# Final feed-forward stage: first matmul batched over pairs of node tiles, with re-cut PSUM use and per-block signalling

A Trainium2 kernel in raw Bass, reviewed for correctness before it was run.

## The reference

~~~python
import numpy as np
import jax
import jax.numpy as jnp
def _softmax(x, axis=-1):
    return jax.nn.softmax(x, axis=axis)
def _gelu(x):
    return jax.nn.gelu(x, approximate=True)
def _silu(x):
    return jax.nn.silu(x)
def _sigmoid(x):
    return jax.nn.sigmoid(x)
def _layernorm(x, axis=-1, eps=1e-05):
    m = jnp.mean(x, axis=axis, keepdims=True)
    v = jnp.var(x, axis=axis, keepdims=True)
    return (x - m) / jnp.sqrt(v + eps)
def _scatter_add(tgt, idx, src, axis=0):
    return tgt.at[idx].add(src)
def _segment_sum(src, seg, n):
    return jax.ops.segment_sum(src, seg, n)
kernel_name = 'mk_gps_d1_gnn_r8_c353ad'
def setup_inputs(seed: int=0):
    np.random.seed(seed)
    _w = jnp.asarray
    def _rec_inputs():
        import jax
        import jax.numpy as jnp
        _gk = jax.random.key(seed)
        x = -0.0001126 + 1 * jax.random.normal(jax.random.fold_in(_gk, 1), (1250, 768), jnp.float32)
        _s = jax.random.randint(jax.random.fold_in(_gk, 2), (20000,), 0, 1250, jnp.int32)
        _d = jax.random.randint(jax.random.fold_in(_gk, 3), (20000,), 0, 1250, jnp.int32)
        _loop = jnp.arange(1250, dtype=jnp.int32)
        src = jnp.concatenate([_s, _d, _loop])
        dst = jnp.concatenate([_d, _s, _loop])
        _o = jnp.argsort(dst, stable=True)
        src = src[_o]
        dst = dst[_o]
        return (x, src, dst)
    x, src, dst = _rec_inputs()
    def _L0_gnn_setup():
        import jax, jax.numpy as jnp
        import numpy as np
        N, E, DM, H, L = (1250, 20000, 768, 8, 2)
        HD = DM // H
        LN_EPS = 1e-05
        SLOPE = 0.2
        def layer_norm(x, w, b):
            mu = jnp.mean(x, axis=-1, keepdims=True)
            var = jnp.mean(jnp.square(x - mu), axis=-1, keepdims=True)
            return (x - mu) * jax.lax.rsqrt(var + LN_EPS) * w + b
        def gatv2_layer(x, Ws, bs, Wd, bd, attn, src, dst):
            hs = (x @ Ws + bs).reshape(N, H, HD)
            hd = (x @ Wd + bd).reshape(N, H, HD)
            hs_e = hs[src]
            e = jax.nn.leaky_relu(hs_e + hd[dst], SLOPE)
            logits = jnp.einsum('ehd,hd->eh', e, attn)
            m = jax.ops.segment_max(logits, dst, num_segments=N)
            ex = jnp.exp(logits - m[dst])
            s = jax.ops.segment_sum(ex, dst, num_segments=N)
            alpha = ex / s[dst]
            out = jax.ops.segment_sum(alpha[..., None] * hs_e, dst, num_segments=N)
            return jax.nn.elu(out).reshape(N, DM)
        key = jax.random.key(seed)
        ks = jax.random.split(key, 12)
        xav = 1.0 / np.sqrt(DM)
        return {'x': jax.random.normal(ks[0], (N, DM), jnp.float32), 'Wsrc': jax.random.uniform(ks[1], (L, DM, DM), jnp.float32, -xav, xav), 'bsrc': jnp.zeros((L, DM), jnp.float32), 'Wdst': jax.random.uniform(ks[2], (L, DM, DM), jnp.float32, -xav, xav), 'bdst': jnp.zeros((L, DM), jnp.float32), 'attn': jax.random.normal(ks[3], (L, H, HD), jnp.float32) * (1.0 / np.sqrt(HD)), 'ln_w': jnp.ones((L, DM), jnp.float32), 'ln_b': jnp.zeros((L, DM), jnp.float32), 'on_w': jnp.ones((DM,), jnp.float32), 'on_b': jnp.zeros((DM,), jnp.float32), 'src': jax.random.randint(ks[4], (E,), 0, N, jnp.int32), 'dst': jax.random.randint(ks[5], (E,), 0, N, jnp.int32)}
    _L0_gnn_all = _L0_gnn_setup()
    _L0_gnn_in = {k: v for k, v in _L0_gnn_all.items() if k in ('Wsrc', 'bsrc', 'Wdst', 'bdst', 'attn', 'ln_w', 'ln_b', 'on_w', 'on_b')}
    del _L0_gnn_all
    def _L0_mix_setup():
        import jax, jax.numpy as jnp
        import numpy as np
        H = 12
        D = 64
        EPS = 1e-06
        def _phi(x):
            return jnp.where(x > 0, x + 1.0, jnp.exp(x))
        key = jax.random.key(seed)
        k1, k2, k3 = jax.random.split(key, 3)
        B, N, C = (4, 1024, 768)
        x = jax.random.normal(k1, (B, N, C), dtype=jnp.float32)
        W_qkv = jax.random.normal(k2, (C, 3 * C), dtype=jnp.float32) * C ** (-0.5)
        b_qkv = jnp.zeros((3 * C,), dtype=jnp.float32)
        W_out = jax.random.normal(k3, (C, C), dtype=jnp.float32) * C ** (-0.5)
        b_out = jnp.zeros((C,), dtype=jnp.float32)
        return {'x': x, 'W_qkv': W_qkv, 'b_qkv': b_qkv, 'W_out': W_out, 'b_out': b_out}
    _L0_mix_all = _L0_mix_setup()
    _L0_mix_in = {k: v for k, v in _L0_mix_all.items() if k in ('W_qkv', 'b_qkv', 'W_out', 'b_out')}
    del _L0_mix_all
    def _L0_ffn_setup():
        import jax, jax.numpy as jnp
        import numpy as np
        B, S, D_IN, D_HID, D_OUT = (32, 512, 768, 384, 768)
        key = jax.random.key(seed)
        k1, k2, k3, k4 = jax.random.split(key, 4)
        init_k = float(np.sqrt(1.0 / D_IN))
        init_k2 = float(np.sqrt(1.0 / D_HID))
        x = jax.random.normal(k1, (B, S, D_IN), dtype=jnp.float32)
        in_weight = jax.random.uniform(k2, (D_HID, D_IN), dtype=jnp.float32, minval=-init_k, maxval=init_k)
        in_bias = jax.random.uniform(k3, (D_HID,), dtype=jnp.float32, minval=-init_k, maxval=init_k)
        out_weight = jax.random.uniform(k4, (D_HID, D_OUT), dtype=jnp.float32, minval=-init_k2, maxval=init_k2)
        return {'x': x, 'in_weight': in_weight, 'in_bias': in_bias, 'out_weight': out_weight}
    _L0_ffn_all = _L0_ffn_setup()
    _L0_ffn_in = {k: v for k, v in _L0_ffn_all.items() if k in ('in_weight', 'in_bias', 'out_weight')}
    del _L0_ffn_all
    return {'x': x, 'src': src, 'dst': dst, 'L0_gnn_Wsrc': _L0_gnn_in['Wsrc'], 'L0_gnn_bsrc': _L0_gnn_in['bsrc'], 'L0_gnn_Wdst': _L0_gnn_in['Wdst'], 'L0_gnn_bdst': _L0_gnn_in['bdst'], 'L0_gnn_attn': _L0_gnn_in['attn'], 'L0_gnn_ln_w': _L0_gnn_in['ln_w'], 'L0_gnn_ln_b': _L0_gnn_in['ln_b'], 'L0_gnn_on_w': _L0_gnn_in['on_w'], 'L0_gnn_on_b': _L0_gnn_in['on_b'], 'L0_mix_W_qkv': _L0_mix_in['W_qkv'], 'L0_mix_b_qkv': _L0_mix_in['b_qkv'], 'L0_mix_W_out': _L0_mix_in['W_out'], 'L0_mix_b_out': _L0_mix_in['b_out'], 'L0_ffn_in_weight': _L0_ffn_in['in_weight'], 'L0_ffn_in_bias': _L0_ffn_in['in_bias'], 'L0_ffn_out_weight': _L0_ffn_in['out_weight']}
def reference(x, src, dst, L0_gnn_Wsrc, L0_gnn_bsrc, L0_gnn_Wdst, L0_gnn_bdst, L0_gnn_attn, L0_gnn_ln_w, L0_gnn_ln_b, L0_gnn_on_w, L0_gnn_on_b, L0_mix_W_qkv, L0_mix_b_qkv, L0_mix_W_out, L0_mix_b_out, L0_ffn_in_weight, L0_ffn_in_bias, L0_ffn_out_weight):
    import jax
    import jax.numpy as jnp
    def _L0_gnn_ref(x, Wsrc, bsrc, Wdst, bdst, attn, ln_w, ln_b, on_w, on_b, src, dst):
        import jax, jax.numpy as jnp
        import numpy as np
        N, E, DM, H, L = (1250, 20000, 768, 8, 2)
        HD = DM // H
        LN_EPS = 1e-05
        SLOPE = 0.2
        def layer_norm(x, w, b):
            mu = jnp.mean(x, axis=-1, keepdims=True)
            var = jnp.mean(jnp.square(x - mu), axis=-1, keepdims=True)
            return (x - mu) * jax.lax.rsqrt(var + LN_EPS) * w + b
        def gatv2_layer(x, Ws, bs, Wd, bd, attn, src, dst):
            hs = (x @ Ws + bs).reshape(N, H, HD)
            hd = (x @ Wd + bd).reshape(N, H, HD)
            hs_e = hs[src]
            e = jax.nn.leaky_relu(hs_e + hd[dst], SLOPE)
            logits = jnp.einsum('ehd,hd->eh', e, attn)
            m = jax.ops.segment_max(logits, dst, num_segments=N)
            ex = jnp.exp(logits - m[dst])
            s = jax.ops.segment_sum(ex, dst, num_segments=N)
            alpha = ex / s[dst]
            out = jax.ops.segment_sum(alpha[..., None] * hs_e, dst, num_segments=N)
            return jax.nn.elu(out).reshape(N, DM)
        h = x
        for l in range(L):
            h_new = gatv2_layer(h, Wsrc[l], bsrc[l], Wdst[l], bdst[l], attn[l], src, dst)
            h = layer_norm(h_new + h, ln_w[l], ln_b[l])
        return layer_norm(h, on_w, on_b)
    def _L0_mix_ref(x, W_qkv, b_qkv, W_out, b_out):
        import jax, jax.numpy as jnp
        import numpy as np
        H = 12
        D = 64
        EPS = 1e-06
        def _phi(x):
            return jnp.where(x > 0, x + 1.0, jnp.exp(x))
        B, N, C = x.shape
        qkv = x @ W_qkv + b_qkv
        qkv = qkv.reshape(B, N, 3, H, D).transpose(2, 0, 3, 1, 4)
        q, k, v = (qkv[0], qkv[1], qkv[2])
        qf = _phi(q)
        kf = _phi(k)
        kv = jnp.einsum('bhnd,bhne->bhde', kf.astype(jnp.float32), v.astype(jnp.float32)).astype(v.dtype)
        y_num = jnp.einsum('bhnd,bhde->bhne', qf, kv)
        z = kf.astype(jnp.float32).sum(axis=2)
        y_den = jnp.einsum('bhnd,bhd->bhn', qf, z.astype(qf.dtype))
        y_den = jnp.maximum(y_den[..., None], EPS)
        y = (y_num / y_den).transpose(0, 2, 1, 3).reshape(B, N, C)
        return y @ W_out + b_out
    def _L0_ffn_ref(x, in_weight, in_bias, out_weight):
        import jax, jax.numpy as jnp
        import numpy as np
        B, S, D_IN, D_HID, D_OUT = (32, 512, 768, 384, 768)
        lead = x.shape[:-1]
        xt = x.reshape(-1, in_weight.shape[1])
        h = jax.nn.gelu(jnp.einsum('td,hd->th', xt, in_weight) + in_bias, approximate=False)
        out = jnp.einsum('th,ho->to', h, out_weight)
        return out.reshape(*lead, out_weight.shape[1])
    xn = _layernorm(x, axis=-1)
    x = x + _L0_gnn_ref(xn, L0_gnn_Wsrc, L0_gnn_bsrc, L0_gnn_Wdst, L0_gnn_bdst, L0_gnn_attn, L0_gnn_ln_w, L0_gnn_ln_b, L0_gnn_on_w, L0_gnn_on_b, src, dst) + _L0_mix_ref(xn[None], L0_mix_W_qkv, L0_mix_b_qkv, L0_mix_W_out, L0_mix_b_out)[0]
    x = x + _L0_ffn_ref(_layernorm(x, axis=-1)[None], L0_ffn_in_weight, L0_ffn_in_bias, L0_ffn_out_weight)[0]
    return x
_drawn_inputs = setup_inputs
def setup_inputs(seed=0):
    import zlib
    import numpy as np
    out = dict(_drawn_inputs(seed))
    spreads = {'L0_gnn_bsrc': (0.0, 0.1),
     'L0_gnn_bdst': (0.0, 0.8),
     'L0_gnn_ln_w': (1.0, 0.2),
     'L0_gnn_ln_b': (0.0, 0.1),
     'L0_gnn_on_w': (1.0, 0.2),
     'L0_gnn_on_b': (0.0, 0.1),
     'L0_mix_b_qkv': (0.0, 0.1),
     'L0_mix_b_out': (0.0, 0.1)}
    factors = {'L0_gnn_Wdst': 4.868, 'L0_mix_W_qkv': 3.93, 'L0_ffn_in_bias': 8.0}
    for name, (base, spread) in spreads.items():
        noise = np.random.default_rng([zlib.crc32(name.encode()), seed]).standard_normal(out[name].shape)
        drawn = base * np.exp(spread * noise) if base else spread * noise
        out[name] = jnp.asarray(drawn.astype(out[name].dtype))
    for name, factor in factors.items():
        out[name] = (out[name] * factor).astype(out[name].dtype)
    return out
~~~

## The kernel before

This version passed the check below.

Parts that the change does not touch are left out, as marked.

~~~python
from contextlib import ExitStack, contextmanager
import concourse.bass as bass
from concourse import mybir
F32, BF16, I32 = mybir.dt.float32, mybir.dt.bfloat16, mybir.dt.int32
ALU, ACT, AX = mybir.AluOpType, mybir.ActivationFunctionType, mybir.AxisListType
P = 128
N, D, E = 1250, 768, 41250
LAYERS, H = 2, 8
HD = D // H
NT = -(-N // P)
FULL = N // P
LAST = N - FULL * P
KC = D // P
HALF = D // 2
HK = P // H
HW = HD + 1
QUAD = 4
HX = HD + QUAD
TX = H * HX
HM = 4
HH = H // HM
G = 4
ME = G * P
TILE_BITS = 7
UNROLL = 4
S = 32
QS = P // S
QS_BITS = 2
NS = NT * QS
TILES = (E + NS * (P - 1)) // P
NM = -(-TILES // G)
COLS = -(-NM * G // P)
SLOTS = COLS * P
NMX = SLOTS // G
SPLIT = 3
SP_ROWS = SPLIT * S
THIRD, THIRD_BITS = 171, 9
BANK = 512
FAR = 1e30
TINY = 1e-30
SLOPE = 0.2
LN_EPS = 1e-5
MIX_EPS = 1e-6
MIX_D = 64
PAIRS = D // P
HID = 384
HC = HID // P
EP, ER = 125, E // 125
RAW = -(-E // ME) * ME
# ... lines 50 to 57 left out
def allocator(nc, ctx):
    def sb(name, shape, dtype=F32):
        return ctx.enter_context(nc.sbuf_tensor(name, shape, dtype))
    return sb
@contextmanager
def signals(nc, names):
    with ExitStack() as ctx:
        sems = [ctx.enter_context(nc.semaphore(name)) for name in names]
# ... lines 66 to 71 left out
def kept_signals(nc, ctx, worn, names):
    sems = [ctx.enter_context(nc.semaphore(name)) for name in names]
# ... lines 74 to 79 left out
ROOT_SEED, ROOT_STEPS = float(0x5f3759df), 3
class Norm:
    SIGNALS = ["stats_done", "order", "applied"]
# ... lines 83 to 135 left out
def sort_edges(src, dst, nc, iota_p, src_pad, dst_pad, unsorted, src_raw, dst_raw, **_):
    C = RAW // ME
    with nc.If(nc.values_load(unsorted[0:1, 0:1], min_val=0, max_val=E) > 0):
        with ExitStack() as ctx:
# ... lines 140 to 149 left out
            ps = ctx.enter_context(nc.psum_tensor("so_ps", [P, G], F32))
# ... lines 151 to 153 left out
            scattered = nc.alloc_semaphore("so_scattered")
            COUNT_STEPS, PLACE_STEPS = NT + 2, 5 * NT + 1
            with nc.Block() as block:
# ... lines 157 to 191 left out
                def _(act):
                    with act.Fori(0, C) as c:
                        act.wait_ge(placed, c + 1)
                        act.wait_ge(place_seen, c + 1)
                        act.activation(place[:], ps[:], ACT.Copy).then_inc(place_ready, 1)
                @block.tensor
                def _(pe):
# ... lines 199 to 246 left out
LATE = 1
EARLY = NT - LATE
def persistent(nc, sb):
    def dram(name, shape, dtype=F32):
        return nc.dram_tensor(name, shape, dtype).ap()
# ... lines 252 to 284 left out
BANKS = 4
SCANS = 4
ADDS = 2 * G
EXPS = 1 + G
TAIL = 3
JOINED, ALONE = ((0, 1), (2, 3)), (4, 5)
LOOPS = (NM - TAIL) // UNROLL
# ... lines 292 to 294 left out
def places_of(nc, engine, places, m, macros, count=NS):
    return nc.values_load_multi_w_load_instructions(places[0:1, bass.ds(m * G, macros * G)], engines=(engine,), min_val=0, max_val=count - 1,
                                                    skip_runtime_bounds_check_because="a count of the blocks before the last one, or a spare one")[1]
def macro(i, k):
    return i * UNROLL + k, k % UNROLL, i + k // UNROLL
AT_SIGNALS = ("cleared", "index_ready", "index_seen", "place_ready", "turned_done", "bent", "heads_done", "scanned", "raised", "dropped",
              "turned_back", "weights_ready", "lined_ready", "spread_ready", "totalled", "added", "firsts", "merge_ready", "merged",
              "merge_seen", "joined", "linear_ready")
def attend_signals(nc):
    return [nc.alloc_semaphore("at_" + s) for s in (*AT_SIGNALS, *(f"{s}{b}" for s in ("local_loaded", "flags_loaded", "gathered") for b in range(UNROLL)))]
class Ahead:
    def __init__(self, nc, sb):
        self.room = sb("ah_room", [P, 2 * G * TX])
        self.w_src, self.w_loaded = self.room[:, 0:KC * D].rearrange("p (c n) -> p c n", c=KC), nc.alloc_semaphore("ah_w_loaded")
# ... lines 309 to 314 left out
def attend(layer, ahead, sums, table, local_rows, run_flags, src_index, dst_local, first_dst, still_first, block_of, sum_of,
           iota_row, split_of, ident, head_rows, quarter_mask, dst_rows, sems, nc, **_):
    with ExitStack() as ctx:
        def sb(name, shape, dtype=F32):
            return ctx.enter_context(nc.sbuf_tensor(f"{name}_{layer}", shape, dtype))
        def psum(name):
            return ctx.enter_context(nc.psum_tensor(f"{name}_{layer}", [P, BANK], F32))
# ... lines 322 to 337 left out
        scaled = [[spread[:].rearrange("p j h d -> p (j h d)")[:, (j * HH + k) * HW:(j * HH + k + 1) * HW] for k in range(HH)] for j in range(G - 1)]
        turned = [psum(f"at_turned{c}") for c in range(BANKS)]
        heads = psum("at_heads")
        back = psum("at_back")
# ... lines 342 to 352 left out
        with nc.Block() as block:
# ... lines 354 to 396 left out
            def _(act):
                def bend(m, b, c, first=False):
                    if not first:
                        act.wait_ge(heads_done, m)
                    act.wait_ge(turned_done, m * KC + (c + 1))
                    act.activation(relu[c][:], turned[chunk(b, c)][:], ACT.Relu, scale=attn_size[:, c:c + 1]).then_inc(bent, 1)
                def drops(m, b):
                    act.wait_ge(scanned, m * SCANS + (SCANS + 2))
                    act.activation(rise[:], left[(b + 1) % 2][:, P - 1:P], ACT.Identity, bias=right[:, 0:1], scale=-1.0).then_inc(raised, 1)
                    act.wait_ge(raised, m + 2)
                    act.activation(drop[:], quarter_mask[:, 0], ACT.Relu, scale=rise[:]).then_inc(dropped, 1)
# ... lines 408 to 444 left out
            def _(pe):
                def turn_chunk(m, b, round, at, c):
# ... lines 447 to 450 left out
                    for j in range(G):
                        into = turned[chunk(b, c)][:, j * P:(j + 1) * P]
                        pe.matmul(into, dst_rows[0:SP_ROWS, bass.ds(at[j], 1), c * P:(c + 1) * P].rearrange("p o d -> p (o d)"),
                                  place[b][:, j * P:(j + 1) * P], start=True, stop=False)
# ... lines 455 to 640 left out
PARTS = ((0, 1), (1, 2), (3, 3), (6, 4))
W_KV = 2 * D
CUT = -(-NT * P // 3)
CUTS = [(at, min(CUT, NT * P - at)) for at in range(0, NT * P, CUT)]
# ... lines 645 to 695 left out
def load_and_mix(keep, lists, first_ps, turn_bias, query_products, query_exp, take_query, bias_turned, x, src, dst, W_qkv, b_qkv, nodes_t, kv, wq, q_bias, wq_loaded, q_bias_loaded, nc, nodes, ident, iota_p, node_of, split_of, iota_row,
                 row_valid, head_mask, head_rows, quarter_mask, src_pad, dst_pad, unsorted, **_):
    with ExitStack() as ctx:
# ... lines 699 to 709 left out
        shift = sb("mx_shift", [P, NT])
        turned = first_ps[:].rearrange("p b n -> p (b n)")
        key_ps = ctx.enter_context(nc.psum_tensor("mx_key_ps", [P, 2, BANK], F32))
        value_ps = ctx.enter_context(nc.psum_tensor("mx_value_ps", [P, 2, BANK], F32))
        kv_ps = ctx.enter_context(nc.psum_tensor("mx_kv_ps", [P, 2, BANK], F32))
# ... lines 715 to 726 left out
        with nc.Block() as block:
# ... lines 728 to 768 left out
            def _(act):
                def normalize(g):
                    first, n = PARTS[g]
                    act.wait_ge(scaled, g + 1)
                    for t in range(first, first + n):
                        act.activation(nodes[:, t, :], nodes[:, t, :], ACT.Identity, bias=shift[:, t:t + 1],
                                       scale=norms[g].rstd[:, t - first:t - first + 1]).then_inc(node_ready, 1)
                def copy_turned(t):
                    act.wait_ge(turned_done, t + 1)
                    act.activation(nodes_t[:, :, t * P:(t + 1) * P], turned[:, 0:D].rearrange("p (c n) -> p c n", c=KC), ACT.Copy).then_inc(turned_copied, 1)
                def key_exp(t):
                    act.wait_ge(low_ready, t + 1)
# ... lines 781 to 803 left out
            def _(pe):
                def turn(t):
# ... lines 806 to 808 left out
                    for c in range(KC):
                        last = pe.transpose(turned[:, c * P:(c + 1) * P], nodes[:, t, c * P:(c + 1) * P], ident[:])
                    last.then_inc(turned_done, 1)
                def product(t, s, ps, taken, done):
# ... lines 813 to 950 left out
ROWS = 4
def mix_queries_out_and_index(keep, lists, first_ps, room, query, query_products, query_exp, take_query, q_done, q_ready, ahead, Wsrc, W_qkv, kv, wq, wq_loaded, out_loads, x, dst, w_out, out_bias, offset, out_loaded, mixed_t, x_mix, late_mixed, nc, ident, iota_p, node_of, split_of, iota_row, src_index,
                      dst_local, first_dst, still_first, block_of, sum_of, src_pad, dst_pad, local_rows, global_rows, run_flags, block_list, **_):
    with ExitStack() as ctx:
# ... lines 955 to 972 left out
        banks = ctx.enter_context(nc.psum_tensor("mx_banks", [P, 6, BANK], F32))
# ... lines 974 to 977 left out
        CH = len(CUTS)
        STEPS = PAIRS * CH
# ... lines 980 to 984 left out
        gathered = nc.alloc_semaphore("ix_gathered")
# ... lines 986 to 1207 left out
def mix(keep, ahead, sums, Wsrc, x, src, dst, W_qkv, b_qkv, W_out, b_out, on_b, k):
    nc = k["nc"]
    with ExitStack() as ctx:
# ... lines 1211 to 1214 left out
        first_ps = ctx.enter_context(nc.psum_tensor("mx_first_ps", [P, 2, BANK], F32))
# ... lines 1216 to 1231 left out
        def query_exp(act, k):
            f, size = k // len(CUTS), CUTS[k % len(CUTS)][1]
            act.wait_ge(q_done, k + 1)
            if k > 1:
                act.wait_ge(q_ready, k - 1)
            act.activation(low[k % 2][:, 0:size], first_ps[:, k % 2, 0:size], ACT.Relu, bias=minus_bias[:, f:f + 1], scale=-1.0).then_inc(q_low, 1)
            act.wait_ge(q_low, k + 1)
            act.activation(low[k % 2][:, 0:size], low[k % 2][:, 0:size], ACT.Exp, scale=-1.0).then_inc(q_exp, 1)
# ... lines 1240 to 1255 left out
class RowNorms:
    def __init__(self, nc, sb, name, parts, kinds):
        self.exponent, self.order, self.rooted = sb(name + "_exponent", [P, kinds * max(n for _, n in parts)]), nc.alloc_semaphore(name + "_order"), nc.alloc_semaphore(name + "_rooted")
# ... lines 1259 to 1289 left out
class Settle:
    def __init__(self, nc, sb, psum, name, layer, sums, nodes, ident, ln_w, ln_b, norms, spare_ps=None, spared=0):
# ... lines 1292 to 1300 left out
        (self.loaded, self.moved, self.order, self.averaged, self.below, self.exp_done, self.lifted, self.settled, self.centred, self.squared,
         self.shrunk, self.finished) = (nc.alloc_semaphore(f"{name}_{s}") for s in (
# ... lines 1303 to 1349 left out
    def square(self, act, t):
        act.wait_ge(self.centred, t + 1)
        if t:
            act.wait_ge(self.squared, t)
        act.activation(self.junk[:], self.nodes[:, t, :], ACT.Square, bias=self.norms.centre_of(t), accum_out=self.norms.spread_of(t)).then_inc(self.squared, 1)
    def shrink(self, dve, t):
        dve.wait_ge(self.squared, t + 1)
# ... lines 1357 to 1362 left out
TURN_PARTS = ((0, 1), (1, 2), (3, 2), (5, 2), (7, 2), (9, 1))
TURNS = len(TURN_PARTS)
MOVED_FIRST = sum(TURN_PARTS[1])
# ... lines 1366 to 1370 left out
def turnover(layer, ahead, Wsrc, bsrc, Wdst, bdst, attn, ln_w, ln_b, sums, dst_rows, worn, index_ready, place_ready, local_loaded, gathered, nc, ident, split_of, local_rows, nodes, table, head_mask,
             src_index, run_flags, global_rows, **_):
    with ExitStack() as ctx:
        sb = allocator(nc, ctx)
        name = f"pr{layer}"
        room = sums[:].rearrange("p s d -> p (s d)")[:, 0:KC * D]
        w_src, bias = ahead.w_src, [sb(f"{name}_b{s}", [P, D]) for s in range(2)]
        if layer:
            w_dst = room.rearrange("p (c n) -> p c n", c=KC)
            slots = dst_rows[:].rearrange("p s d -> p (s d)").bitcast(F32).rearrange("p (q t c n) -> p q t c n", q=QS, t=NT, n=P)
            node_t = [slots[:, 0:2, t] for t in range(NT)]
        else:
            w_dst = sb(name + "_w_dst", [P, KC, D])[:]
            node_t = [turned_nodes(sums)[:, :, t * P:(t + 1) * P].rearrange("p (q c) n -> p q c n", q=2) for t in range(NT)]
        attn_lin, prod = sb(name + "_attn_lin", [P, D]), sb(name + "_prod", [P, D])
        src_row = [ahead.room[:, KC * D + b * TX:KC * D + (b + 1) * TX] for b in range(2)]
        parts = [sb(f"{name}_parts{b}", [P, SPLIT, D], BF16) for b in range(2)]
        turned = ctx.enter_context(nc.psum_tensor(name + "_turned", [P, 2 * BANK], F32))
        ps = [ctx.enter_context(nc.psum_tensor(f"{name}_ps{b}", [P, 2, BANK], F32)) for b in range(2)]
        moved_ps = ctx.enter_context(nc.psum_tensor(name + "_moved_ps", [P, 2, BANK], F32))
        (dst_w_loaded, attn_loaded, attn_ready, bias_loaded, turned_done, node_t_ready, product_done, product_taken, row_ready, order,
         split_ready, split_done, ones_made) = (nc.alloc_semaphore(f"{name}_{s}") for s in (
             "dst_w_loaded", "attn_loaded", "attn_ready", "bias_loaded", "turned_done", "node_t_ready", "product_done",
             "product_taken", "row_ready", "order", "split_ready", "split_done", "ones_made"))
        row_stored, parts_moved = ([nc.alloc_semaphore(f"{name}_{s}{b}") for b in range(2)] for s in ("row_stored", "parts_moved"))
        settle = Settle(nc, sb, moved_ps, f"se{layer}", layer - 1, sums, nodes, ident, ln_w, ln_b, RowNorms(nc, sb, name + "_norms", TURN_PARTS, 1), ps[1], 3) if layer else None
        dst_row = settle.junk if layer else sb(name + "_dst_row", [P, D])
        attn_rows_loaded, attn_turned, ends_loaded, fresh, rest_cleared, sums_cleared = (nc.alloc_semaphore(f"{name}_{s}") for s in (
            "attn_rows_loaded", "attn_turned", "ends_loaded", "fresh", "rest_cleared", "sums_cleared"))
        MOVES = QS * 16
        held = KC * D if layer else NT * D
        flat = sums[:].rearrange("p s d -> p (s d)")
        def buffer(i):
            return node_t[i % NT]
        with nc.Block() as block:
            @block.gpsimd
# ... lines 1407 to 1449 left out
            def _(sp):
# ... lines 1451 to 1460 left out
                for s, b in enumerate((bsrc, bdst)):
                    sp.dma_start(bias[s][:], b[layer:layer + 1, :].broadcast_to([P, D])).then_inc(bias_loaded, 16)
                if settle:
                    for t in range(5):
# ... lines 1465 to 1485 left out
            def _(act):
                def copy_turned(i):
                    act.wait_ge(turned_done, i + 1)
                    act.activation(buffer(i), turned[:, 0:D].rearrange("p (q c n) -> p q c n", q=2, n=P), ACT.Copy).then_inc(node_t_ready, 1)
                def split(t):
                    if t > 1:
                        act.wait_ge(parts_moved[t % 2], MOVES * (t // 2))
                    for s in range(SPLIT):
                        for half in range(2):
                            act.wait_ge(split_ready, 2 * (SPLIT * t + s) + half + 1)
                            act.activation(heads_half(parts[t % 2][:, s, :], half), heads_half(dst_row[:], half), ACT.Copy).then_inc(split_done, 1)
                def scale_attn():
                    act.wait_ge(attn_loaded, 16)
                    act.activation(by_head(attn_lin[:]), prod[:].rearrange("p (h g r) -> p h g r", h=H, r=QUAD), ACT.Copy, scale=SLOPE).then_inc(attn_ready, 1)
                if settle:
                    settle.bend(act, 0)
# ... lines 1502 to 1524 left out
            def _(pe):
                def turn_tile(t):
                    pe.wait_ge(settle.finished, t + 1)
                    if t:
                        pe.wait_ge(node_t_ready, t)
                    for c in range(KC):
                        last = pe.transpose(turned[:, c * P:(c + 1) * P], nodes[:, t, c * P:(c + 1) * P], ident[:])
                    last.then_inc(turned_done, 1)
                def product(i, w, between=None):
                    if settle and i < NT:
                        pe.wait_ge(node_t_ready, i + 1)
                    if i > 1:
                        pe.wait_ge(product_taken, i - 1)
# ... lines 1538 to 1575 left out
            def _(dve):
# ... lines 1577 to 1586 left out
                def source(t):
                    row = src_row[t % 2]
                    if t > 1:
                        dve.wait_ge(row_stored[t % 2], 16 * (t // 2))
                    add_bias(t, row, bias[0])
                    step(dve.tensor_tensor(prod[:], row[:, 0:D], attn_lin[:], ALU.mult))
                    step(dve.tensor_reduce(row[:, D + 1::QUAD], by_head(prod[:]), AX.XY, ALU.add))
                    dve.sem_inc(row_ready, 1)
                def destination(t):
                    add_bias(NT + t, dst_row, bias[1], (split_ready,))
                    for s in range(SPLIT - 1):
                        for half in range(2):
# ... lines 1599 to 1639 left out
                        for t in behind[1:2]:
                            source(t)
                        for t in later[0:1]:
                            take(t)
                else:
                    dve.wait_ge(bias_loaded, 32)
                    dve.wait_ge(attn_ready, 1)
                    for t in range(NT):
                        source(t)
                destination(0)
                dve.wait_ge(fresh, 1)
                for b in range(UNROLL):
                    dve.tensor_copy(ahead.index[b][:], rows_of(src_index, b)).then_inc(index_ready, 1)
                destination(1)
                turn_attn()
                destination(2)
                for b in range(2):
                    dve.wait_ge(local_loaded[b], 16)
                    dve.tensor_scalar(ahead.place[b][:], ahead.place[b][:], split_of[0:SP_ROWS], None, ALU.is_equal).then_inc(place_ready, 1)
                for t in range(3, NT):
                    destination(t)
LAST_PARTS = tuple((t, 2) for t in range(0, NT, 2))
AHEAD = 6
def finish(on_w, in_weight, in_bias, out_weight, W_out, out, ln_w, ln_b, sums, nc, ident, nodes, x_mix, late_mixed, **_):
    with ExitStack() as ctx:
        sb = allocator(nc, ctx)
        gain = sb("fi_gain", [P, D])
        y = sb("fi_y", [P, NT, D])
        w_in_rows = sb("fi_w_in_rows", [P, HC, D])
        w_in = sb("fi_w_in", [P, KC, HID])
        w_out = sb("fi_w_out", [P, HC, D])
        late_w, late_t = sb("fi_late_w", [P, KC, D]), sb("fi_late_t", [P, KC, P])
        bias = sb("fi_bias", [P, HC])
        shift = sb("fi_shift", [P, NT])
        junk = [sb(f"fi_junk{b}", [P, D]) for b in range(2)]
        node_t = [sb(f"fi_node_t{b}", [P, KC, P]) for b in range(2)]
        hidden = [sb(f"fi_hidden{b}", [P, HC, P]) for b in range(2)]
        turned = ctx.enter_context(nc.psum_tensor("fi_turned", [P, 2 * BANK], F32))
        hidden_ps = [ctx.enter_context(nc.psum_tensor(f"fi_hidden_ps{b}", [P, BANK], F32)) for b in range(2)]
        out_ps = ctx.enter_context(nc.psum_tensor("fi_out_ps", [P, 2, BANK], F32))
        moved_ps = ctx.enter_context(nc.psum_tensor("fi_moved_ps", [P, 2, BANK], F32))
        (gain_loaded, w_in_loaded, w_out_loaded, w_turned, w_ready, order, h_centred, h_squared, h_shrunk, summed_up, y_centred, y_squared, scaled,
         node_ready, turned_done, node_t_ready, hidden_done, hidden_ready, out_done, added, stored) = ctx.enter_context(signals(nc, ["fi_" + s for s in (
             "gain_loaded", "w_in_loaded", "w_out_loaded", "w_turned", "w_ready", "order", "h_centred", "h_squared", "h_shrunk", "summed_up",
             "y_centred", "y_squared", "scaled", "node_ready", "turned_done", "node_t_ready", "hidden_done", "hidden_ready", "out_done", "added",
             "stored")]))
        y_loaded = ctx.enter_context(signals(nc, [f"fi_y_loaded{g}" for g in range(len(LAST_PARTS))]))
        late_t_loaded, late_w_loaded0, late_w_loaded1, late_done, late_added = ctx.enter_context(signals(nc, ["fi_" + s for s in (
            "late_t_loaded", "late_w_loaded0", "late_w_loaded1", "late_done", "late_added")]))
        late_w_loaded = late_w_loaded0, late_w_loaded1
        norms = RowNorms(nc, sb, "fi_norms", LAST_PARTS, 3)
        settle = Settle(nc, sb, moved_ps, "se", LAYERS - 1, sums, nodes, ident, ln_w, ln_b, norms, out_ps, AHEAD)
        SETTLED, SUMMED, SCALED = range(3)
        LAST_OF = len(LAST_PARTS) - 1
        def tiles(part):
            return range(2 * part, 2 * part + 2) if 0 <= part < len(LAST_PARTS) else ()
        with nc.Block() as block:
            @block.gpsimd
            def _(pool):
                step = Link(pool, norms.order)
                step(pool.memset(norms.exponent[:], -0.5))
                for part, (t, n) in enumerate(LAST_PARTS):
                    pool.wait_ge(settle.squared, t + n)
                    norms.scales(step, part, SETTLED)
                    pool.wait_ge(h_squared, t + n)
                    norms.scales(step, part, SUMMED)
                    pool.wait_ge(y_squared, t + n)
                    norms.scales(step, part, SCALED)
                    step(pool.tensor_tensor(shift[:, t:t + n], norms.centre[:, SCALED * NT + t:SCALED * NT + t + n],
                                            norms.rstd[:, part + SCALED, 2 * SCALED:2 * SCALED + n], ALU.mult))
                    pool.sem_inc(scaled, 1)
            @block.sync
            def _(sp):
                def load_y(g):
                    sp.dma_start(y[:, 2 * g:2 * g + 2, :], x_mix.rearrange("p (t d) -> p t d", t=NT)[:, 2 * g:2 * g + 2, :]).then_inc(y_loaded[g], 16)
                def load_late_w(half):
                    at = slice(half * HALF, (half + 1) * HALF)
                    sp.dma_start(late_w[:, :, at], W_out[:, at].rearrange("(c p) n -> p c n", p=P)).then_inc(late_w_loaded[half], 16)
                settle.load(sp)
                sp.dma_start(w_in_rows[:], in_weight.rearrange("(c p) n -> p c n", p=P)).then_inc(w_in_loaded, 16)
                sp.dma_start(late_t[:], late_mixed.rearrange("p (c n) -> p c n", c=KC)).then_inc(late_t_loaded, 16)
                sp.dma_start(gain[:], on_w.rearrange("(o n) -> o n", o=1).broadcast_to([P, D])).then_inc(gain_loaded, 16)
                load_y(0)
                load_late_w(0)
                load_late_w(1)
                load_y(LAST_OF)
                sp.dma_start(w_out[:], out_weight.rearrange("(c p) n -> p c n", p=P)).then_inc(w_out_loaded, 16)
                sp.dma_start(bias[:], in_bias.rearrange("(c p) -> p c", p=P), allow_slow_non_contiguous=True).then_inc(w_out_loaded, 16)
                for g in range(1, LAST_OF):
                    load_y(g)
                for t in range(NT):
                    n = P if t < FULL else LAST
                    sp.wait_ge(added, 2 * t + 2)
                    sp.dma_start(out[t * P:t * P + n, :], y[0:n, t, :]).then_inc(stored, 16)
                sp.wait_ge(stored, 16 * NT)
            @block.scalar
            def _(act):
                def square_h(t):
                    act.wait_ge(h_centred, t + 1)
                    if t:
                        act.wait_ge(h_squared, t)
                    act.activation(junk[0][:], nodes[:, t, :], ACT.Square, bias=norms.centre_of(t, SUMMED),
                                   accum_out=norms.spread_of(t, SUMMED)).then_inc(h_squared, 1)
                def square_y(t):
                    act.wait_ge(y_centred, t + 1)
                    if t:
                        act.wait_ge(y_squared, t)
                    act.activation(junk[1][:], y[:, t, :], ACT.Square, bias=norms.centre_of(t, SCALED),
                                   accum_out=norms.spread_of(t, SCALED)).then_inc(y_squared, 1)
                def normalize(t):
                    act.wait_ge(scaled, t // 2 + 1)
                    act.activation(nodes[:, t, :], y[:, t, :], ACT.Identity, bias=shift[:, t:t + 1], scale=norms.rstd_of(t, SCALED)).then_inc(node_ready, 1)
                def copy_turned(t):
                    act.wait_ge(turned_done, t + 1)
                    if t > 1:
                        act.wait_ge(hidden_done, t - 1)
                    act.activation(node_t[t % 2][:], turned[:, 0:D].rearrange("p (c n) -> p c n", c=KC), ACT.Copy).then_inc(node_t_ready, 1)
                def gelu(t):
                    act.wait_ge(hidden_done, t + 1)
                    if t > 1:
                        act.wait_ge(out_done, 2 * (t - 1))
                    for c in range(HC):
                        act.activation(hidden[t % 2][:, c, :], hidden_ps[t % 2][:, c * P:(c + 1) * P], ACT.Gelu, bias=bias[:, c:c + 1]).then_inc(hidden_ready, 1)
                def turn_weight(c):
                    act.wait_ge(w_turned, c + 1)
                    act.activation(w_in[:, :, c * P:(c + 1) * P], turned[:, 0:D].rearrange("p (c n) -> p c n", c=KC), ACT.Copy).then_inc(w_ready, 1)
                settle.bend(act, 0)
                settle.bend(act, 1)
                settle.square(act, 0)
                settle.square(act, 1)
                settle.bend(act, 2)
                turn_weight(0)
                square_h(0)
                turn_weight(1)
                square_h(1)
                settle.bend(act, 3)
                turn_weight(2)
                for part in range(len(LAST_PARTS) + 1):
                    done, now, coming = (tiles(part + k) for k in (-1, 0, 1))
                    if part:
                        if part > 1:
                            copy_turned(done[0])
                        for t in coming[0:1]:
                            settle.bend(act, t)
                        copy_turned(done[1])
                        for t in now:
                            square_h(t)
                        for t in coming[1:2]:
                            settle.bend(act, t)
                        if part == 1:
                            act.wait_ge(w_out_loaded, 32)
                        gelu(done[0])
                    for t in now:
                        square_y(t)
                    if part:
                        gelu(done[1])
                    for t in now:
                        normalize(t)
                    if part == 0:
                        copy_turned(now[0])
                    for t in coming:
                        settle.square(act, t)
            @block.tensor
            def _(pe):
                def turn_node(t):
                    pe.wait_ge(node_ready, t + 1)
                    if t:
                        pe.wait_ge(node_t_ready, t)
                    for c in range(KC):
                        last = pe.transpose(turned[:, c * P:(c + 1) * P], nodes[:, t, c * P:(c + 1) * P], ident[:])
                    last.then_inc(turned_done, 1)
                def hide(t):
                    pe.wait_ge(node_t_ready, t + 1)
                    if t > 1:
                        pe.wait_ge(hidden_ready, HC * (t - 1))
                    for n in range(HC):
                        for c in range(KC):
                            last = pe.matmul(hidden_ps[t % 2][:, n * P:(n + 1) * P], w_in[:, c, n * P:(n + 1) * P], node_t[t % 2][:, c, :],
                                             start=c == 0, stop=c == KC - 1)
                    last.then_inc(hidden_done, 1)
                def put_out(t):
                    pe.wait_ge(hidden_ready, HC * (t + 1))
                    for half in range(2):
                        if t:
                            pe.wait_ge(added, 2 * t + half - 1)
                        else:
                            pe.wait_ge(settle.averaged, AHEAD)
                        for c in range(HC):
                            last = pe.matmul(out_ps[:, half, 0:HALF], hidden[t % 2][:, c, :], w_out[:, c, half * HALF:(half + 1) * HALF],
                                             start=c == 0, stop=c == HC - 1)
                        last.then_inc(out_done, 1)
                def turn_weights(c):
                    if c:
                        pe.wait_ge(w_ready, c)
                    else:
                        pe.wait_ge(w_in_loaded, 16)
                    for n in range(KC):
                        last = pe.transpose(turned[:, n * P:(n + 1) * P], w_in_rows[:, c, n * P:(n + 1) * P], ident[:])
                    last.then_inc(w_turned, 1)
                def late_product(half):
                    if half == 0:
                        pe.wait_ge(late_t_loaded, 16)
                    pe.wait_ge(late_w_loaded[half], 16)
                    for c in range(KC):
                        last = pe.matmul(hidden_ps[half][:, 0:HALF], late_t[:, c, :], late_w[:, c, half * HALF:(half + 1) * HALF],
                                         start=c == 0, stop=c == KC - 1)
                    last.then_inc(late_done, 1)
                def move(t):
                    if AHEAD <= t < NT:
                        settle.move(pe, t)
                for t in range(4):
                    settle.move(pe, t)
                for c in range(HC):
                    turn_weights(c)
                settle.move(pe, 4)
                late_product(0)
                late_product(1)
                pe.wait_ge(w_ready, HC)
                for part in range(len(LAST_PARTS)):
                    one, two = tiles(part)
                    turn_node(one)
                    if part:
                        put_out(one - 1)
                    else:
                        settle.move(pe, 5)
                        pe.wait_ge(w_out_loaded, 32)
                    turn_node(two)
                    move(one + 5)
                    if part == 0:
                        pe.wait_ge(late_added, 2)
                    hide(one)
                    hide(two)
                    move(one + 6)
                    put_out(one)
                put_out(NT - 1)
            @block.vector
            def _(dve):
                settling = Link(dve, settle.order)
                def centre_h(t):
                    dve.wait_ge(settle.finished, t + 1)
                    dve.tensor_scalar(norms.centre_of(t, SUMMED), norms.total_of(t, SUMMED), -1.0 / D, None, ALU.mult).then_inc(h_centred, 1)
                def centre_y(t):
                    dve.wait_ge(summed_up, t + 1)
                    dve.tensor_scalar(norms.centre_of(t, SCALED), norms.total_of(t, SCALED), -1.0 / D, None, ALU.mult).then_inc(y_centred, 1)
                def shrink_h(t):
                    dve.wait_ge(h_squared, t + 1)
                    dve.scalar_tensor_tensor(nodes[:, t, :], nodes[:, t, :], norms.centre_of(t, SUMMED), gain[:], ALU.add, ALU.mult).then_inc(h_shrunk, 1)
                def sum_up(t):
                    dve.wait_ge(h_shrunk, t + 1)
                    norms.ready(dve, t, SUMMED)
                    dve.scalar_tensor_tensor(y[:, t, :], nodes[:, t, :], norms.rstd_of(t, SUMMED), y[:, t, :], ALU.mult, ALU.add,
                                             accum_out=norms.total_of(t, SCALED)).then_inc(summed_up, 1)
                def add(t):
                    dve.wait_ge(node_ready, t + 1)
                    for half in range(2):
                        row = y[:, t, half * HALF:(half + 1) * HALF]
                        dve.wait_ge(out_done, 2 * t + half + 1)
                        dve.tensor_tensor(row, out_ps[:, half, 0:HALF], row, ALU.add).then_inc(added, 1)
                def take(t):
                    settle.take(settling, t)
                    settle.lift(dve, t)
                def close(t):
                    settle.shrink(dve, t)
                    settle.close(dve, t, norms.total_of(t, SUMMED))
                    centre_h(t)
                def add_late():
                    dve.wait_ge(y_loaded[LAST_OF], 16)
                    for half in range(2):
                        row = y[:, EARLY, half * HALF:(half + 1) * HALF]
                        dve.wait_ge(late_done, half + 1)
                        dve.tensor_tensor(row, hidden_ps[half][:, 0:HALF], row, ALU.add).then_inc(late_added, 1)
                def sum_rows(t):
                    shrink_h(t)
# ... lines 1913 to 1945 left out
def program(nc, x, src, dst, Wsrc, bsrc, Wdst, bdst, attn, ln_w, ln_b, on_w, on_b, W_qkv, b_qkv, W_out, b_out,
            in_weight, in_bias, out_weight, out):
    with ExitStack() as ctx:
# ... lines 1949 to 1951 left out
        with ExitStack() as inner, ExitStack() as held:
            ahead, worn = Ahead(nc, allocator(nc, inner)), []
            mix(lambda names: kept_signals(nc, held, worn, names), ahead, sums, Wsrc, x, src, dst, W_qkv, b_qkv, W_out, b_out, on_b, k)
            dst_rows = inner.enter_context(nc.sbuf_tensor("dst_rows", [P, NS, D], BF16, side="right"))
# ... lines 1956 to 1963 left out
_INS = (['x', 'src', 'dst']
# ... lines 1965 to 1967 left out
def kernel(**inputs):
# ... lines 1969 to 1974 left out
    for name in _INS:
        a = _np.ascontiguousarray(inputs[name])
        arrays[f"in_{name}"] = a
        args.append(nc.dram_tensor(f"in_{name}", a.shape, _mybir.dt.from_np(a.dtype), kind="ExternalInput").ap())
    out = nc.dram_tensor("out_0", (N, D), F32, kind="ExternalOutput").ap()
# ... lines 1980 to 1983 left out
~~~

## The change

The hidden-layer product in `finish` now handles two node tiles per weight load. `node_t` becomes one `[P, KC, 2, P]` buffer, so each matmul streams 256 columns instead of 128 and the number of weight loads halves. The three hidden blocks of a pair are packed into the two existing `hidden_ps` banks through `pair_ps`. Each block raises `hidden_done` on its own so that Gelu can start early, and `put_out` moves later in the tensor queue to give ScalarE time to finish.

~~~diff
--- before.py
+++ after.py
@@ -1671,9 +1671,9 @@
         late_w, late_t = sb("fi_late_w", [P, KC, D]), sb("fi_late_t", [P, KC, P])
         bias = sb("fi_bias", [P, HC])
         shift = sb("fi_shift", [P, NT])
         junk = [sb(f"fi_junk{b}", [P, D]) for b in range(2)]
-        node_t = [sb(f"fi_node_t{b}", [P, KC, P]) for b in range(2)]
+        node_t = sb("fi_node_t", [P, KC, 2, P])
         hidden = [sb(f"fi_hidden{b}", [P, HC, P]) for b in range(2)]
         turned = ctx.enter_context(nc.psum_tensor("fi_turned", [P, 2 * BANK], F32))
         hidden_ps = [ctx.enter_context(nc.psum_tensor(f"fi_hidden_ps{b}", [P, BANK], F32)) for b in range(2)]
         out_ps = ctx.enter_context(nc.psum_tensor("fi_out_ps", [P, 2, BANK], F32))
@@ -1690,8 +1690,10 @@
         norms = RowNorms(nc, sb, "fi_norms", LAST_PARTS, 3)
         settle = Settle(nc, sb, moved_ps, "se", LAYERS - 1, sums, nodes, ident, ln_w, ln_b, norms, out_ps, AHEAD)
         SETTLED, SUMMED, SCALED = range(3)
         LAST_OF = len(LAST_PARTS) - 1
+        def pair_ps(n):
+            return hidden_ps[n // 2][:, n % 2 * 2 * P:(n % 2 + 1) * 2 * P]
         def tiles(part):
             return range(2 * part, 2 * part + 2) if 0 <= part < len(LAST_PARTS) else ()
         with nc.Block() as block:
             @block.gpsimd
@@ -1751,16 +1753,16 @@
                     act.activation(nodes[:, t, :], y[:, t, :], ACT.Identity, bias=shift[:, t:t + 1], scale=norms.rstd_of(t, SCALED)).then_inc(node_ready, 1)
                 def copy_turned(t):
                     act.wait_ge(turned_done, t + 1)
                     if t > 1:
-                        act.wait_ge(hidden_done, t - 1)
-                    act.activation(node_t[t % 2][:], turned[:, 0:D].rearrange("p (c n) -> p c n", c=KC), ACT.Copy).then_inc(node_t_ready, 1)
+                        act.wait_ge(hidden_done, HC * (t // 2))
+                    act.activation(node_t[:, :, t % 2, :], turned[:, 0:D].rearrange("p (c n) -> p c n", c=KC), ACT.Copy).then_inc(node_t_ready, 1)
                 def gelu(t):
-                    act.wait_ge(hidden_done, t + 1)
                     if t > 1:
                         act.wait_ge(out_done, 2 * (t - 1))
                     for c in range(HC):
-                        act.activation(hidden[t % 2][:, c, :], hidden_ps[t % 2][:, c * P:(c + 1) * P], ACT.Gelu, bias=bias[:, c:c + 1]).then_inc(hidden_ready, 1)
+                        act.wait_ge(hidden_done, HC * (t // 2) + c + 1)
+                        act.activation(hidden[t % 2][:, c, :], pair_ps(c)[:, t % 2 * P:(t % 2 + 1) * P], ACT.Gelu, bias=bias[:, c:c + 1]).then_inc(hidden_ready, 1)
                 def turn_weight(c):
                     act.wait_ge(w_turned, c + 1)
                     act.activation(w_in[:, :, c * P:(c + 1) * P], turned[:, 0:D].rearrange("p (c n) -> p c n", c=KC), ACT.Copy).then_inc(w_ready, 1)
                 settle.bend(act, 0)
@@ -1807,17 +1809,17 @@
                         pe.wait_ge(node_t_ready, t)
                     for c in range(KC):
                         last = pe.transpose(turned[:, c * P:(c + 1) * P], nodes[:, t, c * P:(c + 1) * P], ident[:])
                     last.then_inc(turned_done, 1)
-                def hide(t):
-                    pe.wait_ge(node_t_ready, t + 1)
-                    if t > 1:
-                        pe.wait_ge(hidden_ready, HC * (t - 1))
+                def hide(one, two):
+                    pe.wait_ge(node_t_ready, two + 1)
+                    if one:
+                        pe.wait_ge(hidden_ready, HC * one)
                     for n in range(HC):
                         for c in range(KC):
-                            last = pe.matmul(hidden_ps[t % 2][:, n * P:(n + 1) * P], w_in[:, c, n * P:(n + 1) * P], node_t[t % 2][:, c, :],
+                            last = pe.matmul(pair_ps(n), w_in[:, c, n * P:(n + 1) * P], node_t[:, c, :, :].rearrange("p k n -> p (k n)"),
                                              start=c == 0, stop=c == KC - 1)
-                    last.then_inc(hidden_done, 1)
+                        last.then_inc(hidden_done, 1)
                 def put_out(t):
                     pe.wait_ge(hidden_ready, HC * (t + 1))
                     for half in range(2):
                         if t:
@@ -1858,20 +1860,21 @@
                 for part in range(len(LAST_PARTS)):
                     one, two = tiles(part)
                     turn_node(one)
                     if part:
-                        put_out(one - 1)
+                        put_out(one - 2)
                     else:
                         settle.move(pe, 5)
                         pe.wait_ge(w_out_loaded, 32)
                     turn_node(two)
                     move(one + 5)
                     if part == 0:
                         pe.wait_ge(late_added, 2)
-                    hide(one)
-                    hide(two)
+                    hide(one, two)
+                    if part:
+                        put_out(one - 1)
                     move(one + 6)
-                    put_out(one)
+                put_out(NT - 2)
                 put_out(NT - 1)
             @block.vector
             def _(dve):
                 settling = Link(dve, settle.order)
~~~

## The check

The check is the build for the chip, then a run in the instruction-level simulator with its race detector on. The run must end, and the outputs must be finite and agree with the reference within bounds. The ways it can end:

A. it passes
B. a data race: two accesses to the same memory (SBUF, PSUM or DRAM) that nothing orders, a PSUM bank conflict among them
C. a semaphore race: a wait that different increments can meet, or an increment or clear that is not ordered with a wait and can change what the wait sees
D. deadlock or hang: instructions wait on each other for ever, whether the build finds the cycle, the simulator stops, or the run times out
E. NaN or inf turns up in an output or on the way
F. wrong values: finite, but they differ from the reference by more than the check allows
G. a read of memory that was never written or still holds another tile's data, or an access out of bounds
H. the build refuses the kernel: no space, an operand or instruction that the hardware rules do not allow, or a check of the builder such as low-precision accumulation
I. the chip stops the program with an error

## The review, before the run

Constants: NT=10, KC=6, HC=3, P=128, BANK=512, giving five pairs of tiles.

**1. `hidden_ps` banks (highest risk).**
- `pair_ps(0)` is `hidden_ps[0][:, 0:256]`, `pair_ps(1)` is `hidden_ps[0][:, 256:512]`, and `pair_ps(2)` is `hidden_ps[1][:, 0:256]`. Blocks 0 and 1 therefore share one 2 KiB bank on all partitions.
- `hide` now runs `last.then_inc(hidden_done, 1)` after each block and goes straight on to the next.
- `gelu(t)` waits `hidden_done >= HC * (t // 2) + c + 1`. For c=0 of pair k that is 3k+1, which shows only that block 0 is finished.
- ScalarE may then read columns 0:128 of `hidden_ps[0]` while TensorE writes columns 256:512 of the same bank. PE does not wait for this Gelu before block 1, and the Gelu does not wait for 3k+2.
- Columns are disjoint, but the Trainium skill's PSUM page says a TensorE write and a ScalarE access collide per bank and quadrant, whatever the address.
- The overlap is real in the last pair. After `copy_turned(9)` the next ScalarE work is `gelu(8)`. Its `out_done >= 14` was met by `put_out(6)`, which precedes `turn_node(9)`. It starts when block 0 ends, just as PE begins the six matmuls of block 1.
- The old code raised `hidden_done` once per tile, after all three blocks, and put the next tile in the other bank, so this pair of accesses was ordered.
- Reading block 1 while block 2 is written is safe, because block 2 is in the other bank. `gelu(odd)` comes after `gelu(even)` c=2, so it is safe too.

**2. Reuse of `hidden_ps` across pairs.** `hide` waits `hidden_ready >= HC * one`, which means every Gelu of earlier pairs. The first pair waits `late_added >= 2`. Safe.

**3. Accumulation bits.** `start=c == 0` of block 1 clears the bits of block 0's columns, not the data, and block 0 is already complete. Safe.

**4. `node_t`.** `copy_turned(t)` waits `HC * (t // 2)`: 3 for t=2,3 and 6 for t=4,5. The previous pair's matmuls are then finished. `hide` waits `node_t_ready >= two + 1`, so both halves are written. Safe.

**5. `hidden`.** `gelu(t)` waits `out_done >= 2 * (t - 1)`, which is `put_out(t - 2)` complete. `put_out(t)` waits 3(t+1) of `hidden_ready`. Safe.

**6. Order and counts.** PE issues `put_out` as 0 in part 1, then 1 after `hide(2, 3)`, 2 after `turn_node(4)`, and so on, with 8 and 9 at the end. Each tile appears once and in order. `hidden_done` ends at 15 and `hidden_ready` at 30, each raised by one engine, so there is no semaphore ambiguity.

**7. Deadlock.** PE and ScalarE alone make progress.
- The VectorE loop is not shown. `put_out(0)` now follows `turn_node(2)`, and `put_out(1)` follows `hide(2, 3)`, which needs `copy_turned(3)`, queued behind `settle.bend(act, 6)`.
- If VectorE issues `add(1)` before the work that feeds `bend(6)`, a cycle forms. This is a real second risk that the shown text cannot close.
- The bank overlap of pair 0 would come before any such stall.

**8. Shapes and space.** `node_t[:, c, :, :]` merges to 256 contiguous fp32 columns, within 512, and every output stays inside one bank. The copy is `[128, 6, 128]` on both sides. SBUF size is unchanged. Safe.

**9. Numerics.** The sums run in the same order as before.

**Least trusted:** `act.wait_ge(hidden_done, HC * (t // 2) + c + 1)` at c=0, together with `hidden_ps[n // 2]`. Blocks 0 and 1 should both wait for 3k+2.

Chances: A 14%, B 66%, C 1%, D 14%, E 1%, F 1%, G 1%, H 1%, I 1%.

Forecast: B.

## The result

The version failed with a data race.

~~~text
PsumBankConflict: PSUM bank conflict (core 0): Activation READ(fi_hidden_ps0) and the earlier PE WRITE(fi_hidden_ps0) both use PSUM bank 2, partitions 0-31, and nothing orders them: the earlier instruction is PE instruction #19753 and engine Activation is only synchronized with PE instructions through #19747. Two engines may not access one 2048-byte PSUM bank within the same 32-partition quadrant at the same time, reads included and whether or not their bytes overlap (here partitions 0-127 on PE and 0-127 on Activation): the bank is one single-ported RAM per partition and the hardware does not arbitrate. On trn2 the NEFF runs to completion and NRT reports TRAINIUM_NC_ERROR_TYPE_PSUM_COLLISION (NRT_EXEC_COMPLETED_WITH_ERR, code 1004), a colliding read can return corrupted data and a colliding Activation or DVE write is mostly dropped; measured for every pairing of a PE write, an Activation read or write and a DVE read or write in one block, clean across quadrants and across banks. Order the two with a semaphore wait, or put them on different banks. (neuron-cc's scheduler fences such pairs, in a pass concourse does not run; Tile serializes the accesses to each PSUM bank.)
Prior Instruction I-59332 :  PE Matmult out=[dt.float32@fi_hidden_ps0_set+256:[[512, 128], [1, 256]]] in=[dt.float32@fi_node_t_set+1280:[[1536, 128], [1, 256]], dt.float32@fi_w_in_set+2048:[[2304, 128], [1, 128]]] start_tensor_calc=False stop_tensor_calc=True tile_size=(128, 128) tile_position=(0, 0)  update:S[fi_hidden_done]++1
Current Instruction I-58881 : ACT Activation wait:S[fi_hidden_done]>=1 out=[dt.float32@fi_hidden0_set:[[384, 128], [1, 128]]] in=[dt.float32@fi_hidden_ps0_set:[[512, 128], [1, 128]], dt.float32@fi_bias_set:[[3, 128], [1, 1]], 1, 0] func=ActivationFunctionType.Gelu  update:S[fi_hidden_ready]++1
~~~

## The repair

A later version passed the same check. Against the failing version:

~~~diff
--- before.py
+++ after.py
@@ -1754,19 +1754,19 @@
                 def copy_turned(t):
                     act.wait_ge(turned_done, t + 1)
                     if t > 1:
                         act.wait_ge(hidden_done, HC * (t // 2))
                     act.activation(node_t[:, :, t % 2, :], turned[:, 0:D].rearrange("p (c n) -> p c n", c=KC), ACT.Copy).then_inc(node_t_ready, 1)
                 def gelu(t):
                     if t > 1:
                         act.wait_ge(out_done, 2 * (t - 1))
                     for c in range(HC):
-                        act.wait_ge(hidden_done, HC * (t // 2) + c + 1)
+                        act.wait_ge(hidden_done, HC * (t // 2) + max(c + 1, 2))
                         act.activation(hidden[t % 2][:, c, :], pair_ps(c)[:, t % 2 * P:(t % 2 + 1) * P], ACT.Gelu, bias=bias[:, c:c + 1]).then_inc(hidden_ready, 1)
                 def turn_weight(c):
                     act.wait_ge(w_turned, c + 1)
                     act.activation(w_in[:, :, c * P:(c + 1) * P], turned[:, 0:D].rearrange("p (c n) -> p c n", c=KC), ACT.Copy).then_inc(w_ready, 1)
                 settle.bend(act, 0)
                 settle.bend(act, 1)
                 settle.square(act, 0)
                 settle.square(act, 1)
                 settle.bend(act, 2)
~~~

## Why

**The fault.** Two parts of the changed code conflict. A tile's blocks shared one bank before the change too, but then `hidden_done` rose once, after all three were complete.

- `pair_ps(n)` returns `hidden_ps[n // 2][:, n % 2 * 2 * P:(n % 2 + 1) * 2 * P]`. Block 0 takes columns 0:256 and block 1 columns 256:512 of the same tensor, `hidden_ps[0]`, which is one 2048-byte bank. Block 2 goes to `hidden_ps[1]`.
- `last.then_inc(hidden_done, 1)` moved inside the loop over `n`. The wait on `hidden_done` in `gelu(t)` became `act.wait_ge(hidden_done, HC * (t // 2) + c + 1)`, which for c=0 of pair k is 3k+1. That value shows only that block 0 is complete.

TensorE issues block 1 straight after block 0, with no wait between them. ScalarE, released by block 0, may read columns 0:128 of the bank while block 1 is still being written. Nothing orders the two.

**Reading the message.**

- The reader has `wait:S[fi_hidden_done]>=1`, writes `fi_hidden0_set` at offset 0 and reads `fi_hidden_ps0_set` at offset 0. This is `gelu(0)` at c=0.
- The writer's output is at `fi_hidden_ps0_set+256`, which is block 1.
- Its moving operand is at `fi_node_t_set+1280`. One c of `node_t` holds 2 * 128 = 256 elements, so c=5.
- Its weights are at `fi_w_in_set+2048`. One c of `w_in` holds 384, and 5 * 384 + 128 = 2048, so n=1 and c=5. This is the last matmul of block 1 in the first pair.
- ScalarE is synchronised through PE #19747 and the conflict is with #19753. The difference of 6 equals KC, which fits the six matmuls of block 1 coming after the increment that ends block 0.

The columns are disjoint, but the rule covers the whole bank within each 32-partition quadrant.

Before the change this could not happen. `hidden_done` rose once per tile, after all three blocks, and the next tile wrote the other bank.

**The repair.** The only changed line waits for `HC * (t // 2) + max(c + 1, 2)`. For c = 0, 1, 2 that gives 3k+2, 3k+2 and 3k+3.

- ScalarE now touches `hidden_ps[0]` only after blocks 0 and 1 are both complete.
- While it reads there, TensorE may write block 2, which is in the other bank.
- Block 2 is read only after 3k+3.
- The next write to either bank waits for `hidden_ready >= HC * one`, which counts every Gelu of earlier pairs.

Every Gelu read of the two banks is then ordered with the writes of `hide`, so this is a cure and not a way of silencing the check. For odd tiles the new value changes nothing, because c=2 of the even tile has already passed 3k+3. The wait cannot deadlock the pair, though it delays the first Gelu, because TensorE waits for no Gelu between block 0 and block 1.

**What has nothing to do with it.** The repair leaves the merged `node_t`, the 256-column matmul, the `copy_turned` wait and the moved `put_out` calls as they were, and the later version passed. They are neither the cause nor a second failure under this check.

**Not settled.** The message reports a missing ordering. It does not show whether the two accesses met in simulated time in the first pair, where ScalarE has `square_h(2)`, `square_h(3)` and a `bend` between `copy_turned(1)` and `gelu(0)`. The same missing order exists in the later pairs by the code, but only the first is reported.

## On a chip

Yes, whenever the two accesses meet in time: the Trainium skill's page "PSUM — Partial Sum Buffer" says the hardware does not arbitrate, colliding reads mostly return wrong data, and the run ends with status 1004. By the code the last pair is the likeliest place, since `gelu(8)` has no other ScalarE work between it and `copy_turned(9)`; no chip run is shown.

## The review in hindsight

The review named the cause, the letter and the repair. The deciding step was to write out what each `pair_ps(n)` covers, see that "Blocks 0 and 1 therefore share one 2 KiB bank on all partitions", and set that against the c=0 wait of 3k+1. It judged the pair by bank rather than by column, which is the rule that the tool applied. Its advice, "Blocks 0 and 1 should both wait for 3k+2", is what `max(c + 1, 2)` does.

It argued the overlap in time from the last pair, while the report is for the first. That is no error, since it also said that the overlap of pair 0 would come before any stall, and the detector needs only missing order.

The 14% for deadlock rested on lines that are left out. The passing repair keeps the new `put_out` order, so that risk did not materialise.

## What to carry to other kernels

When a completion signal is made finer, from once per tile to once per block, list which blocks share a PSUM bank. Check that a read of any block is ordered, by a wait on one side or the other, with every other engine's access to that bank in the same 32-partition quadrants, before it and after it, even when the columns are disjoint. When outputs are repacked into banks, redo this list, because a per-block wait that is sound with one block per bank can be unsound with two.
